# A change to a kernel

A Trainium2 kernel in raw Bass. Each change is traced through the code before it is run; then its result is given, and at the end why.

## The inputs

The reference program's inputs, by name, type and shape:

~~~text
x: float32 [6250, 256]
src: int32 [200000]
dst: int32 [200000]
L0_gnn_W: float32 [512, 256]
L0_gnn_b: float32 [256]
L0_mix_W_qkv: float32 [256, 768]
L0_mix_b_qkv: float32 [768]
L0_mix_W_out: float32 [256, 256]
L0_mix_b_out: float32 [256]
L0_ffn_router_w: float32 [8, 256]
L0_ffn_w1: float32 [8, 682, 256]
L0_ffn_w2: float32 [8, 256, 682]
L0_ffn_w3: float32 [8, 682, 256]
~~~

## The kernel

This version passes the check below. Parts that the changes do not touch are left out, as marked.

~~~python
import concourse.bass as bass
from concourse import mybir
from contextlib import ExitStack
# ... lines 4 to 9 stand in the diff
ACT = mybir.ActivationFunctionType
AX = mybir.AxisListType
RMAX = bass.bass_isa.ReduceOp.max
NODES = 6250
C = 256
KC = C // P
TILES = -(-NODES // P)
NPAD = TILES * P
LAST = NODES - (TILES - 1) * P
# ... lines 19 to 28 left out
FULL = HID // P
HT_FULL = EXP * FULL
REST = HID - FULL * P
# ... lines 32 to 34 left out
BT = 4
NB = BT * P
NODE_GROUPS = -(-TILES // BT)
# ... lines 38 to 41 left out
XS = 1024.0
# ... lines 43 to 47 left out
BLOCKS = (2 * NODES + EXP * (P - 1)) // P
# ... lines 49 to 58 left out
RING = 4
# ... lines 60 to 62 left out
PER = EJ * MARKS
# ... lines 64 to 66 left out
PAIRS = P // 2
PCH = -(-TILES * PAIRS // P)
HALVES = (13, PCH - 13)
# ... lines 70 to 73 left out
XW = 2 * C + 2
# ... lines 75 to 96 left out
def tiles_in(g):
    return BT if not isinstance(g, int) else min(BT, TILES - BT * g)
def gnn_mix_moe(nc, x, srcT, dstT, dst_rows, Wg, bg, Wq, Wk, WvT, bq, bk, bv, Wo, bo, rwT, wT, outT):
    with ExitStack() as ctx:
        def sem(name):
            return ctx.enter_context(nc.semaphore(name))
        def sems(name, n):
            return [sem(f"{name}_{i}") for i in range(n)]
        def dram(name, shape, dt=F32):
            return nc.dram_tensor(name, shape, dt).ap()
        XH = dram("xn_split", (NPAD, 2 * C), F16)
# ... lines 108 to 110 left out
        WD = dram("w_split", (EXP * P, WEXP), F16)
        MARK = dram("edge_marks", (P, PER))
        EDGES_AT = dram("edge_windows", (STARTS, P), I32)
        def at(name, shape, dt, where):
            return nc.alloc_sbuf_tensor_at(name, shape, dt, offset=origin + where)
        origin = (nc.sbuf_base + 31) // 32 * 32
        ctx.enter_context(nc.sbuf_tensor("arena", [P, 213760 // 4], F32))
        wexp = at("wexp", [P, EXP, WEXP], F16, 0)
# ... lines 119 to 125 stand in the diff
        found = at("found", [P, PCH * P], I32, 54784)
        rng_t = at("ranges", [P, 560], F32, 70080)
        wsp = at("wsp", [P, 2, 2 * 2 * HID], F16, 22016)
        adj = at("adj", [P, 2, TILES, P], F16, 34112)
        count = at("count", [P, P + AD, 2], F16, 59200)
        hot = at("hot", [P, 2, OH // 2, P + AD, 2], F16, 62816)
        key_b = at("key_b", [P, PCH * P], F16, 73248)
        key_a = at("key_a", [P, PCH * P], F16, 73248 + 6400)
        xres = at("xres", [P, TILES, XW], F16, 86048)
        GROUP = EXP * 2 * WEXP
        xt = at("xt", [P, 2, BT, C], F32, GROUP)
        xnt = at("xnt", [P, 2, BT, C], F32, GROUP + 8192)
        neigh = at("neigh", [P, 2, BT, C], F32, GROUP + 16384)
        query = at("query", [P, BT, C], F32, GROUP + 24576)
        turned = at("turned", [P, BT, C], F32, GROUP + 28672)
        graph = at("graph", [P, BT, C], F32, GROUP + 32768)
        x2 = at("x2", [P, BT, C], F32, GROUP + 36864)
        xrow = at("xrow", [P, 2, BT, XROW], F16, GROUP + 40960)
# ... lines 144 to 162 left out
        FIXED = GROUP + 50688
# ... lines 164 to 171 left out
        ident = at("ident", [P, P], F32, FIXED + 13376)
        ident_h = at("ident_h", [P, P], F16, FIXED + 13888)
        before = at("before", [P, P], F32, FIXED + 14144)
# ... lines 175 to 177 left out
        SMALL = FIXED + 16512
# ... lines 179 to 192 left out
        gts = at("gts", [EXP, P], F32, SMALL + 3904)
        one = at("one", [P, 1], F32, SMALL + 4416)
# ... lines 195 to 198 left out
        pstart = at("pstart", [P, PCH], I32, SMALL + 8864)
# ... lines 200 to 216 left out
        two = at("two", [P, 2, BT], F32, SMALL + 6528)
        expf = at("expf", [P, BLOCKS], F32, SMALL + 6560)
        expi = at("expi", [P, BLOCKS], I32, SMALL + 7008)
        rowi = at("rowi", [P, BLOCKS], I32, SMALL + 7456)
        padi = at("padi", [P, EXP], I32, SMALL + 7904)
        gsel = at("gsel", [P, 2, EXP + 1], F32, SMALL + 7936)
        blk = at("blk", [P, BLOCKS], F32, SMALL + 8032)
        cnt = at("cnt", [P, 8 * EXP], F32, SMALL + 8480)
        cmp_ = at("cmp", [P, EXP, BLOCKS], F32, GROUP + 32768)
        jump = at("jump", [P, EXP, BLOCKS], F32, GROUP + 36864)
        def tiles4(a):
# ... lines 228 to 234 stand in the diff
        gflat = xnt[:, :, :, :].rearrange("p a t c -> p (a t c)")
        wvt_s = gflat[:, 0:512].rearrange("p (k c) -> p k c", c=C)
# ... lines 237 to 242 stand in the diff
        drow = drow_t[:, :, :]
        kidx, dmin, dmax = rng[:, 0:EJ], rng[:, 20:20 + EJ], rng[:, 40:40 + EJ]
        ra, rb = by_tile_t[:, 0, :, :], by_tile_t[:, 1, :, :]
        rloc, rall = rng[:, 100:100 + 2 * TILES], rng[:, 200:200 + 2 * TILES]
        run = [rng[:, 300 + 64 * i:300 + 64 * i + TILES] for i in range(2)]
        bank = [ctx.enter_context(nc.psum_tensor(f"bank{i}", [P, 512], F32)) for i in range(8)]
        PQ, PT, AG, AB = bank[0:2], bank[2:4], (bank[5], bank[4]), bank[6:8]
        PR = PQ[1]
        H1, H3, HTP, XTP, YP = bank[0:2], bank[2:4], bank[4:6], bank[6], bank[7]
# ... lines 252 to 254 left out
        s_x = sems("s_x", BT)
        s_xst = sems("s_xst", 2)
        s_w = sems("s_w", 4)
        s_wk = sem("s_wk")
        s_srcs = sem("s_srcs")
        s_mst = sem("s_mst")
# ... lines 261 to 267 stand in the diff
        s_raw = sems("s_raw", 4)
        s_wst = sems("s_wst", 2)
        s_wl = sems("s_wl", EXP)
        s_x1st = sems("s_x1st", 2)
        s_scat = sems("s_scat", 2)
        s_fill = sem("s_fill")
        s_xb = sems("s_xb", RING)
        s_acc = sem("s_acc")
        s_sum = sems("s_sum", 4)
        s_out = sems("s_out", 2)
# ... lines 278 to 289 left out
        s_lnh = sem("s_lnh")
        s_lnl = sem("s_lnl")
# ... lines 292 to 298 left out
        s_k4 = sem("s_k4")
        s_kx = sem("s_kx")
# ... lines 301 to 308 left out
        s_ready = sem("s_ready")
# ... lines 310 to 314 left out
        s_pidx = sem("s_pidx")
        s_pstart = sem("s_pstart")
# ... lines 317 to 356 left out
        s_h = sems("s_h", 2)
        s_sig = sems("s_sig", 2)
        s_hid = sems("s_hid", 2)
        s_htp = sems("s_htp", 2)
        s_hi = sems("s_hi", 2)
        s_lo = sems("s_lo", 2)
# ... lines 363 to 365 left out
        s_outs = sems("s_outs", 2)
# ... lines 367 to 370 left out
        def rows_of(t, first, n):
            return t[ds(first * P, n * P), :].rearrange("(t p) c -> p t c", p=P)
# ... lines 373 to 387 left out
        def pairs(n):
            return [(i, range(2 * i, min(2 * i + 2, n))) for i in range((n + 1) // 2)]
# ... lines 390 to 397 left out
        def key_tiles(r):
            half, which = divmod(r - 2, 2)
            tiles = ((mine_a, mine_b), (late_a, late_b))[half][which]
            return tiles, (key_a, key_b)[which], HALVES[0] * P * half, HALVES[half]
        def first_pass(step):
            for s in range(NODE_GROUPS + 2):
                step(s, s % BT, {i: tiles_in(s + i) if 0 <= s + i < NODE_GROUPS else 0 for i in range(-2, 3)})
# ... lines 405 to 420 left out
        def _(sp):
            def load_group(g, k):
                if not (isinstance(g, int) and g < BT):
                    sp.wait_ge(s_kx, BT * (g - BT) + BT)
                    sp.sem_inc(s_sp, 1)
                    sp.wait_ge(s_lnl, g - BT + 1)
                sp.dma_start(xin[k], rows_of(x, BT * g, BT)).then_inc(s_x[k], 16)
# ... lines 428 to 433 left out
            for dst_, src_ in ((wk_s[:, :, :], Wk.rearrange("(k p) c -> p k c", p=P)), (bk_b[:, :], bk.broadcast_to((P, C)))):
# ... lines 435 to 449 left out
            for k in range(SPARE):
                sp.dma_start(XD[EXP * REGION + k * P:EXP * REGION + (k + 1) * P, :], padrow[:, :].bitcast(I32)).then_inc(s_fill, 16)
# ... lines 452 to 460 stand in the diff
                    if c < 3 * LOADS:
                        load_weights(c)
                if sizes[2] and s >= 2:
                    load_group(s + 2, (k + 2) % BT)
                if s == 3:
                    sp.wait_ge(s_mark, 1)
                    sp.dma_start(MARK, mark[:, :]).then_inc(s_mst, 16)
                if s == 4:
                    sp.wait_ge(s_comb, 1)
                    sp.dma_start(comb[0:P - 1, EJ * P:EJ * P + P], comb[1:P, 0:P]).then_inc(s_halo, 16)
                    sp.wait_ge(s_halo, 16)
                    to = EDGES_AT.rearrange("(p i) e -> p i e", i=PER)
                    windows = bass.AP(comb[:, :].tensor, comb[:, :].offset, [[EJ * P + P, P], [EDGE, PER], [1, P]])
                    for i in range(0, PER, PER // 4):
                        sp.dma_start(to[:, i:i + PER // 4, :], windows[:, i:i + PER // 4, :]).then_inc(s_est, 16)
            first_pass(step)
            def load_nodes(g, par):
                n = tiles_in(g)
                if not isinstance(g, int) or g > 1:
# ... lines 480 to 484 left out
                sp.dma_start(xt[:, par, 0:n, :], rows_of(x, BT * g, n)).then_inc(s_tile[par], 16)
                sp.dma_start(xnt[:, par, 0:n, :], rows_of(XT, BT * g, n)).then_inc(s_tile[par], 16)
            def load_raw(c):
# ... lines 488 to 500 left out
                else:
                    sp.wait_ge(s_wz, 1)
                    for e in range(EXP):
                        for to, n, t, p in rest_pieces(e):
                            sp.dma_start(raw(c)[to:to + n, e, :], wT[2, p:p + n, t * C:(t + 1) * C]).then_inc(s_raw[c % 4], 16)
            def store_split(c):
                sp.wait_ge(s_wlo, c + 1)
                sp.sem_inc(s_sp, 1)
                to = WD.rearrange("(e p) j -> p e j", p=P)
                if c < 2 * KC * EXP // 2:
# ... lines 511 to 513 left out
                    sp.dma_start(to[:, e:e + 2, first:first + 2 * HID],
                                 wsp[:, c % 2, :].rearrange("p (e j) -> p e j", j=2 * HID)).then_inc(s_wst[c % 2], 16)
                elif c < CHUNKS - 1:
                    e = c - 2 * KC * EXP // 2
                    sp.dma_start(to[:, e, W1W3:WEXP].rearrange("p (h j) -> p h j", h=2)[:, :, 0:FULL * C],
                                 wsp[:, c % 2, 0:2 * FULL * C].rearrange("p (h j) -> p h j", h=2)).then_inc(s_wst[c % 2], 16)
                else:
# ... lines 521 to 530 stand in the diff
            sp.wait_ge(s_wvo, 1)
            load_nodes(0, 0)
# ... lines 533 to 542 left out
            def node_group(g, par, sums):
# ... lines 544 to 546 left out
                sp.dma_start(rows_of(ACC, BT * g, n), xt[:, par, 0:n, :]).then_inc(s_x1st[par], 16)
                if not (isinstance(g, int) and g + 2 >= NODE_GROUPS):
# ... lines 549 to 554 left out
            for e in range(STORED + 1):
                sp.wait_ge(s_wl[e], 16)
                sp.sem_inc(s_ready, 1)
            for par in range(2):
                sp.wait_ge(s_x1st[par], 16 * ((NODE_GROUPS + 1 - par) // 2))
                sp.wait_ge(s_scat[par], 2 * 16 * sum(tiles_in(g) for g in range(par, NODE_GROUPS, 2)))
# ... lines 561 to 566 left out
            for e in range(STORED + 1, EXP):
                sp.wait_ge(s_wl[e], 16)
                sp.sem_inc(s_ready, 1)
# ... lines 570 to 577 left out
            sp.wait_ge(s_acc, 16 * BLOCKS)
            def load_sums(g):
# ... lines 580 to 582 left out
                sp.dma_start(sums_in[:, g // 2 % 2, g % 2, 0:n, :], rows_of(ACC, BT * g, n)).then_inc(s_sum[g % 4], 16)
# ... lines 584 to 596 left out
        def _(pool):
# ... lines 598 to 605 left out
            pool.memset(one[:, :], 1.0).then_inc(s_const, 1)
            pool.memset(gts[:, :], 1.0).then_inc(s_const, 1)
            pool.memset(erow[:, 2 * C:2 * C + 2], 1.0).then_inc(s_const, 1)
            pool.memset(padrow[:, 0:ID_AT], 0.0).then_inc(s_const, 1)
            pool.memset(padrow[:, ID_AT + 2:XROW], 0.0).then_inc(s_const, 1)
# ... lines 611 to 616 stand in the diff
            pool.memset(before[:, :], 1.0).then_inc(s_ident, 1)
            pool.wait_ge(s_ident, 3)
            pool.affine_select(out=ident[:, :], in_=ident[:, :], compare_op=ALU.not_equal, fill=1.0,
# ... lines 620 to 622 left out
            pool.iota(nodeid[:, :], [[P, BT * NODE_GROUPS]], base=0, channel_multiplier=1).then_inc(s_const, 1)
            pool.iota(offs8[:, :], [[REGION, EXP]], base=0, channel_multiplier=0, allow_small_or_imprecise_dtypes=True)\
                .then_inc(s_const, 1)
            pool.iota(blk[:, :], [[1, BLOCKS]], base=0, channel_multiplier=0, allow_small_or_imprecise_dtypes=True)\
# ... lines 627 to 630 left out
            def gather_extra(t):
# ... lines 632 to 634 left out
                with pool.If(n > 0):
                    with pool.Fori(0, n) as i:
# ... lines 637 to 643 left out
                        pool.indirect_dma_start(erow[:, 0:2 * C], None, XH,
                                                bass.IndirectOffsetOnAxis(ap=esrc[:, 0:1], axis=0)).then_inc(s_xr, 16)
            def scatter(g, par):
                pool.wait_ge(s_slot, g + 1)
                pool.sem_inc(s_pool, 1)
                for q in range(tiles_in(g)):
                    rows_ = LAST if isinstance(g, int) and BT * g + q == TILES - 1 else P
                    for k in range(2):
                        pool.indirect_dma_start(XD, bass.IndirectOffsetOnAxis(ap=sloti[0:rows_, par, k, q:q + 1], axis=0),
                                                xrow[0:rows_, par, q, :].bitcast(I32), None).then_inc(s_scat[par], 16)
# ... lines 654 to 669 stand in the diff
            pool.wait_ge(s_round_out, ROUNDS)
            pool.iota(count[:, 0:P, :], [[1, P], [0, 2]], base=0, channel_multiplier=0, allow_small_or_imprecise_dtypes=True)\
                .then_inc(s_const, 1)
            pool.iota(count[:, P:P + AD, :], [[1, AD], [0, 2]], base=0, channel_multiplier=0, allow_small_or_imprecise_dtypes=True)\
# ... lines 674 to 682 stand in the diff
                for q in range(sums // GI):
                    gather_extra(BT * (g + 1) + q)
                scatter(g, par)
            node_groups(pool, node_group)
            def block_(i, k):
# ... lines 688 to 692 left out
                pool.indirect_dma_start(ACC, bass.IndirectOffsetOnAxis(ap=xb[:, k, ID_AT:ID_AT + 2].bitcast(I32), axis=0),
# ... lines 694 to 696 left out
        def _(act):
            def round_out(s, r):
                a, b_ = round_banks(s)
                act.wait_ge(s_round, r + 1)
                if r == 0:
                    act.activation(src_rows[:, 0:4 * P], a[:, :], ACT.Copy)
                    last = act.activation(src_rows[:, 4 * P:8 * P], b_[:, :], ACT.Copy)
# ... lines 704 to 707 left out
                else:
                    _, keys, first, n = key_tiles(r)
                    act.activation(keys[:, first:first + 8 * P], a[:, :].bitcast(F16), ACT.Copy)
                    last = act.activation(keys[:, first + 8 * P:first + n * P], b_[:, :].bitcast(F16)[:, 0:(n - 8) * P], ACT.Copy)
                    if r == ROUNDS - 1:
                        last = act.activation(held[:, 2:3], b_[:, 400:401], ACT.Copy)
                last.then_inc(s_round_out, 1)
            def adjacency(t, q, i):
                act.wait_ge(s_used, GI * t + i + 3)
                if i == 0 and not (isinstance(t, int) and t < 2):
                    act.wait_ge(s_agg, t - 1)
                for j in range(2):
                    first = 2 * OH * i + OH * j
                    last = act.activation(adj[:, q % 2, :, first:first + OH],
                                          AB[j][:, 0:OH * TILES].rearrange("p (d a) -> p a d", a=TILES), ACT.Copy)
                last.then_inc(s_adj, 1)
            def step(s, k, sizes):
                if n := sizes[0]:
                    h = k % 2
                    act.wait_ge(s_lnr, s + 1)
                    for i in range(n):
                        last = act.activation(xin[k][:, i, :], xin[k][:, i, :], ACT.Identity,
                                              scale=sc[:, 16 + 8 * h + i:17 + 8 * h + i],
# ... lines 731 to 744 stand in the diff
                if n := sizes[0]:
                    act.wait_ge(s_lnt, s + 1)
                    if not (isinstance(s, int) and s < 2):
                        act.wait_ge(s_kp, 2 * (s - 2) + 2)
                    for i, tiles in pairs(n):
                        m = len(tiles)
                        last = act.activation(xtb[h][:, 2 * i:2 * i + m, :].rearrange("p t c -> p (t c)"),
                                              bank[2 + 2 * h + i][:, 0:m * C], ACT.Copy)
                    last.then_inc(s_lnc, 1)
                if n := sizes[-1]:
                    o = BT * ((k - 1) % 2)
                    for i, tiles in pairs(n):
# ... lines 757 to 762 stand in the diff
                        last.then_inc(s_k2, 1)
                if s in ROUND_AT:
                    round_out(s, ROUND_AT.index(s))
            first_pass(step)
            act.wait_ge(s_wvo, 1)
            act.activation(wvo[:, :, :].rearrange("p k c -> p (k c)"), bank[2][:, :], ACT.Copy).then_inc(s_wvc, 1)
            def split_high(c):
                act.wait_ge(s_raw[c % 4], chunk_count(c))
                if c >= 2:
                    act.wait_ge(s_wst[c % 2], 16 * (c // 2))
                if c == CHUNKS - 1:
# ... lines 774 to 781 stand in the diff
            act.wait_ge(s_cst, 1)
            for k in range(STEPS):
# ... lines 784 to 787 left out
            def node_group(g, par, sums):
                n = tiles_in(g)
                for k in range(STEPS):
                    q, i = divmod(k, GI)
                    t = BT * (g + 1) + q + 1
                    if k < sums and not (isinstance(t, int) and t >= TILES):
                        adjacency(t, q + 1, i)
                    for j, tiles in halves_of(n):
                        both = slice(tiles[0], tiles[-1] + 1)
                        a, b_ = tiles[0], tiles[-1]
                        if k == 2 + 2 * j:
                            act.wait_ge(s_neigh_psum, 2 * g + j + 1)
                            act.activation(turned[:, both, :], PT[j][:, 0:len(tiles) * C].rearrange("p (t c) -> p t c", c=C), ACT.Copy)\
# ... lines 801 to 822 left out
                        if k == 22 + j:
                            act.wait_ge(s_stat, g + 1)
                            for m in tiles:
                                act.activation(x2[:, m, :], xt[:, par, m, :], ACT.Identity,
                                               scale=st[:, 16 + m:17 + m], bias=st[:, 20 + m:21 + m])
# ... lines 828 to 832 left out
                    if k == 24:
                        if not isinstance(g, int) or g > 1:
                            act.wait_ge(s_scat[par], 2 * BT * 8 * (g - par))
                        act.activation(xrow[:, par, 0:n, 0:C], x2[:, 0:n, :], ACT.Copy, scale=XS).then_inc(s_high, 1)
# ... lines 837 to 843 left out
            def silu(i, a):
# ... lines 845 to 848 left out
                act.activation(sig[:, o:m], H1[a][:, 0:m - o], ACT.Silu, scale=cst[:, 3:4]).then_inc(s_sig[a], 1)
            def high(i, k, a):
                act.wait_ge(s_htp[a], i + 1)
                act.activation(hh[:, k % 2, 0, 3 * a:3 * a + 3, :], HTP[a][:, 0:HALF].rearrange("p (t n) -> p t n", n=P),
                               ACT.Copy).then_inc(s_hi[a], 1)
            def turn_input(i, k):
                act.wait_ge(s_xtp, i + 1)
                act.activation(xbt[:, k % 2, :], XTP[:, 0:C].bitcast(F16), ACT.Copy).then_inc(s_xt, 1)
# ... lines 857 to 868 left out
            for g in range(NODE_GROUPS):
# ... lines 870 to 873 left out
                act.activation(outs[:, g % 2, 0, 0:n], bank[2 * (g % 2)][:, 0:n], ACT.Copy).then_inc(s_outs[0], 1)
        @block.tensor
        def _(pe):
# ... lines 877 to 879 left out
            def open_sum(bank_):
                pe.matmul(bank_[:, :], padrow[:, 0:P], padrow[:, 0:2 * C],
                          start=True, stop=False, skip_group_check=True)
# ... lines 883 to 891 left out
            def gather_sum(t, q, i, extra):
# ... lines 893 to 903 left out
                if i == 0:
                    with pe.If(extra > 0):
                        n = pe.value_load(tab[0:1, 1, ds(t, 1)], min_val=0, max_val=ET)
                        with pe.If(n > 0):
                            done = pe.value_load(tab[0:1, 2, ds(t, 1)], min_val=0, max_val=ET * TILES)
                            with pe.Fori(0, n) as k:
                                pe.wait_ge(s_xr, (done + k) * 16 + 16)
                                pe.wait_ge(s_xh, done + k + 1)
                                pe.matmul(A[:, 0:C], ehot[:, :], erow[:, 0:C], start=False, stop=False,
                                          skip_group_check=True)
                                pe.matmul(A[:, 0:C + 1], ehot[:, :], erow[:, C:2 * C + 1], start=False, stop=False,
                                          skip_group_check=True).then_inc(s_xd, 1)
            def round_(s, r):
# ... lines 917 to 923 left out
                if r < 2:
                    columns = src_f[:, :].rearrange("p (q j) -> p j q", j=EJ)
                    for j in range(8 * r, 8 if r == 0 else EJ):
                        to = (a, b_)[j % 8 // 4]
# ... lines 928 to 930 left out
                else:
                    tiles, _, _, n = key_tiles(r)
                    for j in range(n):
                        to = (a, b_)[j // 8][:, :].bitcast(F16)
# ... lines 935 to 939 left out
            def step(s, k, sizes):
                if n := sizes[0]:
                    h = k % 2
                    if s >= 2:
                        pe.wait_ge(s_lnc, s - 1)
                    if rounds_before(s):
                        pe.wait_ge(s_round_out, rounds_before(s))
                    pe.wait_ge(s_lnx, s + 1)
                    for i in range(n):
                        for c in range(KC):
                            o = (i % 2) * C + c * P
                            last = pe.transpose(bank[2 + 2 * h + i // 2][:, o:o + P],
                                                xin[k][:, i, c * P:(c + 1) * P], ident[:, :])
                    last.then_inc(s_lnt, 1)
                if n := sizes[-1]:
                    pe.wait_ge(s_lnc, s)
                    for i, tiles in pairs(n):
                        if not (isinstance(s, int) and s < 2):
                            pe.wait_ge(s_k2, 2 * (s - 2) + i + 1)
                        for m in tiles:
                            o = bank[6 + i][:, (m % 2) * C:(m % 2) * C + C]
# ... lines 961 to 967 stand in the diff
                        pe.wait_ge(s_round_out, rounds_before(s))
                    round_(s, ROUND_AT.index(s))
                if n := sizes[-2]:
                    for i, tiles in pairs(n):
# ... lines 972 to 994 stand in the diff
            pe.wait_ge(s_round_out, ROUNDS)
            for k in range(KC):
                for d in range(KC):
                    pe.matmul(bank[2][:, k * C:(k + 1) * C], wvt_s[:, d, k * P:(k + 1) * P], wo_s[:, d, :],
                              start=(d == 0), stop=(d == KC - 1))
            for d in range(KC):
                last = pe.matmul(bank[3][:, 0:C], bvr[:, d, :], wo_s[:, d, :], start=(d == 0), stop=(d == KC - 1))
# ... lines 1002 to 1006 left out
            for k in range(KC):
                for d in range(KC):
# ... lines 1009 to 1016 stand in the diff
                if q == 1:
# ... lines 1018 to 1021 left out
            def half(q):
                return slice((q % 2) * C, (q % 2) * C + C)
            def node_group(g, par, sums):
                n = tiles_in(g)
                for k in range(STEPS):
                    q, i = divmod(k, GI)
                    t = BT * (g + 1) + q
                    if k < sums:
                        if not (isinstance(t, int) and t + 1 >= TILES):
# ... lines 1031 to 1105 left out
                    if k == 30:
                        pe.wait_ge(s_mask, g + 1)
                        rows_ = LAST if isinstance(g, int) and g == NODE_GROUPS - 1 else P
# ... lines 1109 to 1117 left out
            def turn_input(i, k):
                pe.wait_ge(s_xb[k % RING], 4 * (i - k % RING) + 16 if not isinstance(i, int) else 16 * (i // RING) + 16)
# ... lines 1120 to 1136 left out
            def turn_hidden(i, a):
# ... lines 1138 to 1140 left out
                for j in range(3):
                    last = pe.transpose(HTP[a][:, j * P:(j + 1) * P], hid[:, (3 * a + j) * P:(3 * a + j + 1) * P], ident[:, :])
                last.then_inc(s_htp[a], 1)
            def second(i, k, e):
                for a in range(2):
                    pe.wait_ge(s_lo[a], i + 1)
                if some(i):
                    pe.wait_ge(s_y, i)
                for j in range(KT):
                    rows_ = P if j < FULL else REST
                    for n, (h, w) in enumerate(((0, 0), (0, 1), (1, 0))):
                        f = last_weight(w, j)
                        last = pe.matmul(YP[:, 0:C], hh[0:rows_, k % 2, h, j, :],
                                         wexp[0:rows_, ds(e, 1), f:f + C].rearrange("p e j -> p (e j)"),
                                         start=(j == 0 and n == 0), stop=(j == KT - 1 and n == 2))
                last.then_inc(s_yp, 1)
# ... lines 1157 to 1169 stand in the diff
                    turn_input(i + 1, k + 1)
# ... lines 1171 to 1180 stand in the diff
                pe.wait_ge(s_sum[g % 4], 16 * (g // 4) + 16)
                if g >= 2:
                    for c in range(KC):
                        pe.wait_ge(s_outs[c], g - 1)
                for c in range(KC):
                    for q in range(n):
                        last = pe.transpose(bank[2 * (g % 2) + c][:, q * P:(q + 1) * P],
                                            sums_in[:, g // 2 % 2, g % 2, q, c * P:(c + 1) * P], ident[:, :])
                last.then_inc(s_turn, 1)
        @block.vector
        def _(dve):
            def link(_=None):
                dve.drain()
# ... lines 1194 to 1209 left out
            def ranges():
# ... lines 1211 to 1221 left out
                kk = kidx[:, None, :].broadcast_to(by_tile)
# ... lines 1223 to 1241 left out
            def node_scales(g, k, n):
                h = k % 2
                dve.wait_ge(s_x[k], 16 * (g // BT) + 16 if isinstance(g, int) else BT * (g - k) + 16)
                if not (isinstance(g, int) and g < 2):
# ... lines 1246 to 1248 left out
                for m in range(n):
                    dve.bn_stats(sts[:, m, :], xin[k][:, m, :])
# ... lines 1251 to 1258 left out
                dve.tensor_tensor(t, mv[:, 0:n, 0], y, ALU.mult)
                link()
# ... lines 1261 to 1268 stand in the diff
                    dve.wait_ge(s_k2, 2 * g + i + 1)
                    a, b_ = tiles[0], tiles[-1] + 1
# ... lines 1271 to 1274 left out
                    for m in tiles:
                        last = dve.tensor_scalar(key2[o + m], key2[o + m], sc[:, 4 + m:5 + m], None, ALU.mult)
                    last.then_inc(s_k2n, 1)
            def greatest(c, m):
                dve.wait_ge(s_w[m], 16 * (c // 4) + 16 if isinstance(c, int) else 4 * (c - m) + 16)
                dve.tensor_reduce(wmx[:, ds(c, 1)], wst[:, m * LCOL:(m + 1) * LCOL], AX.X, ALU.max, apply_absolute_value=True).then_inc(s_wm, 1)
            def centre(weights, cols):
                for i, wgt in enumerate(weights):
# ... lines 1283 to 1286 left out
                for i, wgt in enumerate(weights):
                    dve.tensor_scalar(wgt, wgt, cols[:, 3 + i:4 + i], None, ALU.subtract)
# ... lines 1289 to 1311 left out
            def step(s, k, sizes):
                loads = not isinstance(s, int) or 2 * s < 3 * LOADS
                if loads:
                    greatest(2 * s, 2 * k % 4)
                if sizes[-2]:
                    key_divide(s - 2, k, sizes[-2])
                if loads:
                    greatest(2 * s + 1, (2 * k + 1) % 4)
                if sizes[0]:
                    node_low(s, k, sizes[0])
                if sizes[1]:
                    node_scales(s + 1, (k + 1) % BT, sizes[1])
                if s == 1:
                    ranges()
                if s == 4:
                    edge_words()
                    first_marks()
                if s == 7:
# ... lines 1330 to 1336 stand in the diff
            def halves():
                return [(0, HALVES[0]), (HALVES[0], HALVES[1])]
# ... lines 1339 to 1349 left out
            def first_marks():
# ... lines 1351 to 1359 left out
                dve.drain().then_inc(s_pidx, 1)
            def window_starts():
                dve.wait_ge(s_marks, 16 * PCH)
# ... lines 1363 to 1372 left out
                dve.tensor_copy(pstart[:, :], pgrp[:, :])
                dve.drain().then_inc(s_pstart, 1)
# ... lines 1375 to 1383 stand in the diff
                dve.tensor_scalar(a.bitcast(I32), words, 13, None, ALU.logical_shift_right)
                link()
                dve.tensor_tensor(b_.rearrange("p (c s) -> p c s", s=P), a.bitcast(I32).rearrange("p (c s) -> p c s", s=P),
                                  pair0[:, c:c + n, None].broadcast_to(by_pair), ALU.subtract)
# ... lines 1388 to 1394 left out
                dve.tensor_scalar(b_, to_a[:, :], (AD - 1) / 2, None, ALU.subtract)
# ... lines 1396 to 1401 left out
                dve.tensor_reduce(held[:, half:half + 1], b_, AX.X, ALU.add)
                dve.drain().then_inc(s_keys, 1)
            def centre_query():
                dve.wait_ge(s_wld, 16 * 9)
                centre((wq_s[:, 0, :], wq_s[:, 1, :], bq_b[:, :]), sc[:, 88:94])
                for k in range(KC):
                    dve.tensor_scalar(bvr[:, k, :], ident[:, :], 0.0, bv_s[:, k:k + 1], ALU.mult, ALU.add)
# ... lines 1409 to 1417 left out
            node_scales(0, 0, BT)
            dve.wait_ge(s_wk, 32)
# ... lines 1420 to 1425 stand in the diff
            dve.drain().then_inc(s_nloc, 1)
            def weight_scales():
# ... lines 1428 to 1461 left out
            def neighbours(t, q, par):
# ... lines 1463 to 1468 left out
                dve.tensor_scalar(neigh[:, par, q, :], A[:, 0:C], sc[:, 35:36], 1.0 / XS, ALU.mult, ALU.mult)\
                    .then_inc(s_nei, 1)
            def split_low(c):
# ... lines 1472 to 1474 left out
                dve.scalar_tensor_tensor(out=low, in0=raw(c), scalar=cst[:, n:n + 1], in1=high,
                                         op0=ALU.mult, op1=ALU.subtract).then_inc(s_wlo, 1)
# ... lines 1477 to 1484 left out
            one_hots(1, 0)
# ... lines 1486 to 1491 stand in the diff
            rsqrt(sc[:, 8:10], sc[:, 4:6], sc[:, 12:14])
            dve.tensor_tensor(sc[:, 4:6], sc[:, 4:6], sc[:, 8:10], ALU.mult)
# ... lines 1494 to 1499 left out
            dve.tensor_copy(sbv, bank[3][:, 0:C])
# ... lines 1501 to 1503 left out
            for k in range(KC):
                dve.scalar_tensor_tensor(out=mix[:, k, :], in0=sbv, scalar=sc[:, k:k + 1],
                                         in1=bank[4][:, k * C:(k + 1) * C], op0=ALU.mult, op1=ALU.add)
# ... lines 1507 to 1521 left out
            def node_group(g, par, sums):
                n = tiles_in(g)
                bt = (P, n, EXP)
                for k in range(STEPS):
# ... lines 1526 to 1628 left out
                    if k == 29:
# ... lines 1630 to 1640 left out
                        for q_ in range(n):
                            link()
                            to = tally[:, q_ + 1, :] if q_ + 1 < n else total[:, :]
# ... lines 1644 to 1715 left out
            def low(i, k, a):
                dve.wait_ge(s_hi[a], i + 1)
                dve.tensor_tensor(hh[:, k % 2, 1, 3 * a:3 * a + 3, :], HTP[a][:, 0:HALF].rearrange("p (t n) -> p t n", n=P),
                                  hh[:, k % 2, 0, 3 * a:3 * a + 3, :], ALU.subtract).then_inc(s_lo[a], 1)
# ... lines 1720 to 1741 left out
            for g in range(NODE_GROUPS):
# ... lines 1743 to 1746 left out
                dve.tensor_copy(outs[:, g % 2, 1, 0:n], bank[2 * (g % 2) + 1][:, 0:n]).then_inc(s_outs[1], 1)
# ... lines 1748 to 1784 left out
~~~

## The check

Each version is built for the chip and then run in the instruction-level simulator with its race detector on. The run must end, and the outputs must be finite and agree with the reference within bounds. A version can fail by a data race, a semaphore race, a deadlock, NaN or inf, wrong values, a read of memory that it has not written, or a refusal by the build. The simulator fills memory that was never written with NaN and refuses most reads of bytes that still belong to an earlier tile. The race detector takes semaphore waits and drains, with what follows from them, as order. Queue order serves between TensorE's matmuls and transposes, except in the row-tile case below; on another engine it does not order a compute instruction's write after an earlier compute instruction's read, whatever the distance. It also counts as data races, when nothing orders them, two engines on one PSUM bank and 32-partition quadrant, reads included; two matmuls from different row tiles of one tiling mode into one bank and quadrant; and two Pool instructions in which different Q7 cores both read or both write the same 16 partitions, the cores being counted from each operand's start partition. A wait on an engine's compute instruction covers its earlier compute instructions. Most reads of SBUF or PSUM bytes last written under another tensor's name are refused, padding included.

## Change 1, to the kernel above

~~~diff
--- before.py
+++ after.py
@@ -4,6 +4,7 @@
 P = 128
 F32 = mybir.dt.float32
 F16 = mybir.dt.float16
+BF16 = mybir.dt.bfloat16
 I32 = mybir.dt.int32
 U32 = mybir.dt.uint32
 ALU = mybir.AluOpType
@@ -119,7 +120,12 @@
         wst = at("wst", [P, 4 * LCOL], F32, 0)
         xin_t = at("xin", [P, BT, BT, C], F32, 22016)
         xtb_t = at("xtb", [P, 2, BT, C], F32, 38400)
-        xhb_t = at("xhb", [P, 2, BT, 2 * C], F16, 46592)
+        part_hi = at("part_hi", [P, C], BF16, 38400)
+        part_mid = at("part_mid", [P, C], BF16, 38912)
+        part_low = at("part_low", [P, C], BF16, 39424)
+        part_rest = at("part_rest", [P, C], F32, 39936)
+        bias3 = at("bias3", [P, C], BF16, 72352)
+        ones3 = at("ones3", [P, P], BF16, 72864)
         drow_t = at("drow", [P, EJ, P], I32, 54784)
         by_tile_t = at("by_tile", [P, 2, TILES, EJ], F32, 61440)
         marks = at("marks", [P, PCH, PER], F32, 54784)
@@ -228,7 +234,6 @@
             return a.rearrange("p (t c) -> p t c", c=C)
         xin = [xin_t[:, i, :, :] for i in range(BT)]
         xtb = [xtb_t[:, i, :, :] for i in range(2)]
-        xhb = [xhb_t[:, i, :, :] for i in range(2)]
         key2 = [xt[:, i // BT, i % BT, :] for i in range(2 * BT)]
         key4 = [x2[:, i, :] for i in range(BT)]
         wk_s, bk_b = mix, co_b
@@ -237,6 +242,8 @@
         wo_s = gflat[:, 512:1024].rearrange("p (k c) -> p k c", c=C)
         bv_s = gflat[:, 1024:1024 + KC]
         bvr = gflat[:, 1040:1040 + KC * P].rearrange("p (k c) -> p k c", c=P)
+        sum2 = query[:, 2:4, :].rearrange("p k c -> p (k c)")
+        sum4 = gflat[:, 1296:1296 + 2 * C]
         kxs = query[:, 0:2, :]
         sbv, bo_b = query[:, 2, :], query[:, 3, :]
         rng = rng_t[:, :]
@@ -261,7 +268,10 @@
         s_halo = sem("s_halo")
         s_est = sem("s_est")
         s_marks = sem("s_marks")
-        s_found = sem("s_found")
+        s_found = sems("s_found", 2)
+        s_xhst = sem("s_xhst")
+        s_ksum = sem("s_ksum")
+        s_knorm = sem("s_knorm")
         s_tile = sems("s_tile", 2)
         s_xi = sem("s_xi")
         s_xr = sem("s_xr")
@@ -452,9 +462,6 @@
             sp.dma_start(ACC[NPAD:NPAD + P, :], padrow[:, 0:2 * C].bitcast(F32)).then_inc(s_fill, 16)
             def step(s, k, sizes):
                 if n := sizes[0]:
-                    sp.wait_ge(s_lnl, s + 1)
-                    sp.dma_start(rows_of(XH, BT * s, n), xhb[k % 2][:, 0:n, :]).then_inc(s_xst[k % 2], 16)
-                    sp.dma_start(xres[:, BT * s:BT * s + n, 0:2 * C], xhb[k % 2][:, 0:n, :]).then_inc(s_xst[k % 2], 16)
                     sp.wait_ge(s_lnc, s + 1)
                     sp.dma_start(rows_of(XT, BT * s, n), xtb[k % 2][:, 0:n, :]).then_inc(s_xst[k % 2], 16)
                 for c in (2 * s + 4, 2 * s + 5):
@@ -521,10 +528,10 @@
                     for h, part in enumerate(split(c)):
                         first = last_weight(h, FULL)
                         sp.dma_start(to[:, :, first:first + C], part).then_inc(s_wst[c % 2], 16)
-            sp.wait_ge(s_kx, TILES)
+            sp.wait_ge(s_knorm, 1)
             sp.dma_start(bo_b, bo.broadcast_to((P, C))).then_inc(s_bo, 16)
-            sp.wait_ge(s_xst[0], 48 * 7)
-            sp.wait_ge(s_xst[1], 48 * 6)
+            sp.wait_ge(s_xst[0], 16 * 7)
+            sp.wait_ge(s_xst[1], 16 * 6)
             sp.wait_ge(s_nloc, 1)
             for c in range(3):
                 load_raw(c)
@@ -611,6 +618,7 @@
             pool.iota(padrow[:, ID_AT:ID_AT + 2].bitcast(I32), [[1, 1]], base=NPAD, channel_multiplier=1).then_inc(s_const, 1)
             pool.iota(pair0[:, :], [[2 * P, PCH]], base=0, channel_multiplier=2, allow_small_or_imprecise_dtypes=True)\
                 .then_inc(s_const, 1)
+            pool.memset(ones3[:, :], 1.0)
             pool.memset(xres[:, :, 2 * C:XW], 1.0).then_inc(s_const, 1)
             pool.memset(ident[:, :], 0.0).then_inc(s_ident, 1)
             pool.memset(ones[:, :], 1.0).then_inc(s_ident, 1)
@@ -654,16 +662,42 @@
             pool.wait_ge(s_srcs, 16)
             pool.memset(src_f[:, ETW:EJ * P], 0.0)
             pool.tensor_copy(src_f[:, 0:ETW], src_i[:, :]).then_inc(s_src_f, 1)
-            pool.wait_ge(s_pidx, 1)
-            pool.wait_ge(s_mst, 16)
-            for c in range(PCH):
+            def gather_marks(c):
                 pool.indirect_dma_start(marks[:, c, :], None, MARK, bass.IndirectOffsetOnAxis(ap=pidx[:, c:c + 1], axis=0))\
                     .then_inc(s_marks, 16)
-            pool.wait_ge(s_pstart, 1)
-            pool.wait_ge(s_est, 16 * 4)
-            for c in range(PCH):
+            def gather_windows(c, half):
                 pool.indirect_dma_start(found[:, c * P:(c + 1) * P], None, EDGES_AT,
-                                        bass.IndirectOffsetOnAxis(ap=pstart[:, c:c + 1], axis=0)).then_inc(s_found, 16)
+                                        bass.IndirectOffsetOnAxis(ap=pstart[:, c:c + 1], axis=0)).then_inc(s_found[half], 16)
+            def add_keys(g, k, n):
+                for i, tiles in pairs(n):
+                    pool.wait_ge(s_ksum, 2 * g + i + 1)
+                    pool.wait_ge(s_k4, 2 * g + i + 1)
+                    rows_ = P if n == BT else LAST
+                    m = len(tiles) * C
+                    o = BT * (k % 2) + 2 * i
+                    two = xt[0:rows_, o // BT, o % BT:o % BT + len(tiles), :].rearrange("p t c -> p (t c)")
+                    four = x2[0:rows_, 2 * i:2 * i + len(tiles), :].rearrange("p t c -> p (t c)")
+                    for to, piece in ((sum2, two), (sum4, four)):
+                        last = pool.tensor_tensor(to[0:rows_, 0:m], to[0:rows_, 0:m], piece, ALU.add)
+                    last.then_inc(s_ksum, 1)
+            def step(s, k, sizes):
+                if sizes[-2]:
+                    add_keys(s - 2, k, sizes[-2])
+                if s == 5:
+                    pool.wait_ge(s_pidx, 1)
+                    pool.wait_ge(s_mst, 16)
+                if s in (5, 6):
+                    for c in range(HALVES[0] * (s - 5), HALVES[0] if s == 5 else PCH):
+                        gather_marks(c)
+                if s == 8:
+                    pool.wait_ge(s_pstart, 1)
+                    pool.wait_ge(s_est, 16 * 4)
+                if s in (8, 9):
+                    for c in range(HALVES[0] * (s - 8), HALVES[0] if s == 8 else PCH):
+                        gather_windows(c, s - 8)
+            pool.memset(sum2, 0.0)
+            pool.memset(sum4, 0.0).then_inc(s_ksum, 1)
+            first_pass(step)
             pool.wait_ge(s_keys, 2)
             for par in range(2):
                 pool.memset(xrow[:, par, :, ID_AT + 2:XROW], 0.0).then_inc(s_const, 1)
@@ -674,9 +708,10 @@
                 .then_inc(s_const, 1)
             pool.wait_ge(s_nloc, 1)
             pool.partition_all_reduce(sc[:, 4:7], sc[:, 0:3], P, RMAX).then_inc(s_nall, 1)
-            pool.wait_ge(s_xst[0], 48 * 7)
-            pool.wait_ge(s_xst[1], 48 * 6)
+            pool.wait_ge(s_xst[0], 16 * 7)
+            pool.wait_ge(s_xst[1], 16 * 6)
             pool.wait_ge(s_tab, 1)
+            pool.wait_ge(s_xhst, 16)
             for t in range(BT):
                 gather_extra(t)
             def node_group(g, par, sums):
@@ -731,14 +766,14 @@
                                               bias=sc[:, 20 + 8 * h + i:21 + 8 * h + i])
                     last.then_inc(s_lnx, 1)
                     if not (isinstance(s, int) and s < 2):
-                        act.wait_ge(s_xst[h], 48 * (s // 2))
+                        act.wait_ge(s_xst[h], 16 * (s // 2))
                     act.wait_ge(s_lnx, s + 1)
-                    act.activation(xhb[h][:, 0:n, 0:C], xin[k][:, 0:n, :], ACT.Copy, scale=XS).then_inc(s_lnh, 1)
+                    act.activation(xres[:, BT * s:BT * s + n, 0:C], xin[k][:, 0:n, :], ACT.Copy, scale=XS).then_inc(s_lnh, 1)
                 if n := sizes[-2]:
                     for i, tiles in pairs(n):
                         act.wait_ge(s_k2n, 2 * (s - 2) + i + 1)
                         if not (isinstance(s, int) and s < 3):
-                            act.wait_ge(s_kx, BT * (s - 3) + 2 * i + 2)
+                            act.wait_ge(s_ksum, 2 * (s - 3) + i + 2)
                         for m in tiles:
                             last = act.activation(key4[m], key2[BT * (k % 2) + m], ACT.Square)
                         last.then_inc(s_k4, 1)
@@ -757,6 +792,7 @@
                         act.wait_ge(s_kp, 2 * (s - 1) + i + 1)
                         if not (isinstance(s, int) and s < 3):
                             act.wait_ge(s_kx, BT * (s - 3) + 2 * i + 2)
+                            act.wait_ge(s_ksum, 2 * (s - 3) + i + 2)
                         for m in tiles:
                             last = act.activation(key2[o + m], bank[6 + i][:, (m % 2) * C:(m % 2) * C + C], ACT.Square,
                                                   accum_out=sc[:, 80 + o + m:81 + o + m])
@@ -774,8 +810,10 @@
                     act.wait_ge(s_wst[1], 16 * (CHUNKS // 2))
                 n = chunk_weight(c)
                 act.activation(split(c)[0], raw(c), ACT.Copy, scale=cst[:, n:n + 1]).then_inc(s_whi, 1)
-            act.wait_ge(s_xst[0], 48 * 7)
-            act.wait_ge(s_xst[1], 48 * 6)
+            act.wait_ge(s_lnl, NODE_GROUPS)
+            act.dma_start(rows_of(XH, 0, TILES), xres[:, :, 0:2 * C]).then_inc(s_xhst, 16)
+            act.wait_ge(s_xst[0], 16 * 7)
+            act.wait_ge(s_xst[1], 16 * 6)
             for i in range(GI):
                 adjacency(0, 0, i)
             act.wait_ge(s_kx, TILES)
@@ -961,7 +999,7 @@
                             for c in range(KC):
                                 pe.matmul(o, xtb[(k - 1) % 2][:, m, c * P:(c + 1) * P], wk_s[:, c, :],
                                           start=(c == 0), stop=False)
-                            last = pe.matmul(o, gts[0:1, :], bk_b[0:1, :], start=False, stop=True)
+                            last = pe.matmul(o, ones3[0:3, :], bias3[0:3, :], start=False, stop=True)
                         last.then_inc(s_kp, 1)
                 if s in ROUND_AT:
                     if rounds_before(s):
@@ -972,23 +1010,25 @@
                         pe.wait_ge(s_k4, 2 * (s - 2) + i + 1)
                         for m in tiles:
                             rows_ = P if n == BT else LAST
-                            k2, k4 = key2[BT * (k % 2) + m], key4[m]
+                            k2 = key2[BT * (k % 2) + m]
                             for c in range(KC):
-                                pe.matmul(bank[0][:, c * C:(c + 1) * C], xin[(k - 2) % BT][0:rows_, m, c * P:(c + 1) * P],
-                                          k2[0:rows_, :], start=False, stop=False, skip_group_check=True)
-                            for a, kk in enumerate((k2, k4)):
-                                for c in range(KC):
-                                    last = pe.matmul(bank[1][:, 2 * a + c:2 * a + c + 1], kk[0:rows_, c * P:(c + 1) * P],
-                                                     one[0:rows_, :], start=False, stop=False, skip_group_check=True)
+                                last = pe.matmul(bank[0][:, c * C:(c + 1) * C], xin[(k - 2) % BT][0:rows_, m, c * P:(c + 1) * P],
+                                                 k2[0:rows_, :], start=False, stop=False, skip_group_check=True)
                             last.then_inc(s_kx, 1)
             pe.wait_ge(s_ident, 5)
             pe.wait_ge(s_const, 12)
             pe.wait_ge(s_zero, 1)
             open_sum(bank[0])
-            open_sum(bank[1])
             pe.drain().then_inc(s_zero, 1)
             pe.wait_ge(s_ck, 1)
             first_pass(step)
+            pe.wait_ge(s_ksum, 2 * NODE_GROUPS)
+            for a, sums in enumerate((sum2, sum4)):
+                for c in range(KC):
+                    for h in range(2):
+                        last = pe.matmul(bank[1][:, 2 * a + c:2 * a + c + 1], sums[:, h * C + c * P:h * C + (c + 1) * P], one[:, :],
+                                         start=(h == 0), stop=(h == 1))
+            last.then_inc(s_knorm, 1)
             pe.wait_ge(s_cent, 1)
             pe.wait_ge(s_lnc, NODE_GROUPS)
             pe.wait_ge(s_k2, 2 * NODE_GROUPS - 1)
@@ -1009,8 +1049,7 @@
                     last = pe.matmul(bank[4][:, k * C:(k + 1) * C], kxs[:, d, k * P:(k + 1) * P], wvo[:, d, :],
                                      start=(d == 0), stop=(d == KC - 1))
             last.then_inc(s_mp, 1)
-            pe.wait_ge(s_xst[0], 48 * 7)
-            pe.wait_ge(s_xst[1], 48 * 6)
+            pe.wait_ge(s_lnl, NODE_GROUPS)
             pe.wait_ge(s_tab, 1)
             extra = pe.value_load(tab[0:1, 0, TROW - 1:TROW], min_val=0, max_val=1)
             for q in range(BT):
@@ -1157,13 +1196,20 @@
             def expert(i):
                 return pe.value_load(expi[0:1, ds(i, 1)], min_val=0, max_val=EXP - 1)
             pe.wait_ge(s_blocks, 2)
+            run = {}
             def block_(i, k):
+                if k == 0:
+                    run.clear()
+                    run[0] = expert(i)
+                    pe.wait_ge(s_ready, run[0] + 1)
                 if not some(i):
                     turn_input(0, 0)
-                e = expert(i)
-                pe.wait_ge(s_ready, e + 1)
+                e = run[k]
                 pe.wait_ge(s_xt, i + 1)
                 first(i, k, 0, e)
+                if k < RING - 1 and not (isinstance(i, int) and i == BLOCKS - 1):
+                    run[k + 1] = expert(i + 1)
+                    pe.wait_ge(s_ready, run[k + 1] + 1)
                 if some(i):
                     turn_hidden(i - 1, 1)
                 if not (isinstance(i, int) and i == BLOCKS - 1):
@@ -1171,10 +1217,10 @@
                 first(i, k, 1, e)
                 turn_hidden(i, 0)
                 if some(i):
-                    second(i - 1, k - 1, expert(i - 1))
+                    second(i - 1, k - 1, run[k - 1] if k else expert(i - 1))
             blocks(pe, block_)
             turn_hidden(BLOCKS - 1, 1)
-            second(BLOCKS - 1, BLOCKS - 1, expert(BLOCKS - 1))
+            second(BLOCKS - 1, BLOCKS - 1, run[(BLOCKS - 1) % RING])
             pe.wait_ge(s_y, BLOCKS)
             for g in range(NODE_GROUPS):
                 n = tiles_in(g)
@@ -1261,8 +1307,9 @@
                 dve.tensor_scalar(sh, t, -1.0, None, ALU.mult).then_inc(s_lnr, 1)
             def node_low(g, k, n):
                 dve.wait_ge(s_lnh, g + 1)
-                dve.scalar_tensor_tensor(out=xhb[k % 2][:, 0:n, C:2 * C], in0=xin[k][:, 0:n, :], scalar=XS,
-                                         in1=xhb[k % 2][:, 0:n, 0:C], op0=ALU.mult, op1=ALU.subtract).then_inc(s_lnl, 1)
+                tiles = slice(BT * g, BT * g + n)
+                dve.scalar_tensor_tensor(out=xres[:, tiles, C:2 * C], in0=xin[k][:, 0:n, :], scalar=XS,
+                                         in1=xres[:, tiles, 0:C], op0=ALU.mult, op1=ALU.subtract).then_inc(s_lnl, 1)
             def key_divide(g, k, n):
                 o = BT * (k % 2)
                 for i, tiles in pairs(n):
@@ -1330,7 +1377,7 @@
                     window_starts()
                 if s == 9:
                     keys(0)
-                if s == 10:
+                if s == 11:
                     keys(1)
                 if s == NODE_GROUPS:
                     centre_query()
@@ -1375,9 +1422,8 @@
             def keys(half):
                 c, n = halves()[half]
                 to_a, to_b = ((mine_a, mine_b), (late_a, late_b))[half]
-                if half == 0:
-                    dve.wait_ge(s_found, 16 * PCH)
-                    dve.wait_ge(s_est, 16 * 4)
+                dve.wait_ge(s_found[half], 16 * n)
+                dve.wait_ge(s_est, 16 * 4)
                 words = found[:, c * P:(c + n) * P]
                 a, b_ = near[:, 0:n * P], part[:, 0:n * P]
                 by_pair = (P, n, P)
@@ -1420,6 +1466,22 @@
             centre((wk_s[:, 0, :], wk_s[:, 1, :], bk_b[:, :]), sc[:, 88:94])
             dve.wait_ge(s_ident, 5)
             dve.tensor_copy(ident_h[:, :], ident[:, :])
+            link()
+            dve.tensor_copy(part_hi[:, :], bk_b[:, :])
+            link()
+            dve.tensor_tensor(part_rest[:, :], bk_b[:, :], part_hi[:, :], ALU.subtract)
+            link()
+            dve.tensor_copy(part_mid[:, :], part_rest[:, :])
+            link()
+            dve.tensor_tensor(part_rest[:, :], part_rest[:, :], part_mid[:, :], ALU.subtract)
+            link()
+            dve.tensor_copy(part_low[:, :], part_rest[:, :])
+            dve.tensor_scalar(bias3[:, :], part_hi[:, :], ident[:, 0:1], None, ALU.mult)
+            link()
+            for row, third in ((1, part_mid), (2, part_low)):
+                dve.scalar_tensor_tensor(out=bias3[:, :], in0=third[:, :], scalar=ident[:, row:row + 1], in1=bias3[:, :],
+                                         op0=ALU.mult, op1=ALU.add)
+                link()
             dve.drain().then_inc(s_ck, 1)
             first_pass(step)
             dve.tensor_reduce(sc[:, 0:3], wmx[:, :].rearrange("p (n t) -> p n t", n=3), AX.X, ALU.max)
@@ -1486,6 +1548,7 @@
             weight_scales()
             dve.wait_ge(s_kx, TILES)
             dve.tensor_copy(kxs.rearrange("p k c -> p (k c)"), bank[0][:, :]).then_inc(s_kxs, 1)
+            dve.wait_ge(s_knorm, 1)
             dve.tensor_copy(sc[:, 0:4], bank[1][:, 0:4])
             link()
             dve.tensor_scalar(sc[:, 4:6], sc[:, 2:4], TINY, None, ALU.max)
~~~

### Trace

1. Hunks in order.
- BF16 added.
- xhb (46592) is dropped; part_hi/mid/low/rest go to 38400..40960, bias3 to 72352, ones3 to 72864.
- sum2 lies over query[2:4], sum4 over xnt floats 1296..1807.
- s_found is split in two; s_xhst, s_ksum and s_knorm are new.
- SP no longer stores hi/lo, s_xst drops from 48 to 16 per group, and `s_kx` becomes `s_knorm` before bo_b.
- Pool gets ones3, add_keys and stepped gathers.
- ACT writes hi into xres and issues one XH DMA.
- PE uses a bf16 bias matmul, key-norm matmuls after the pass, and expert indices held in run.
- DVE builds bias3, writes lo into xres, and runs keys(1) at step 11.

2. Placement. drow is at 54784 and by_tile at 61440, 6656 bytes apart, so EJ = 13. rng_t ends at 70080+2240 = 72320. bias3 spans 72352..72864 and ones3 72864..73120; key_b starts at 73248. found ends at 54784+12800 = 67584. hot may reach these bytes, but one_hots runs on DVE after the pass. By then key_divide(12) has waited s_k2 >= 25, which follows s_kp of group 12 and so PE's last bias3 read. part_* share bytes with xtb. ACT first writes xtb after s_lnt, and PE starts the pass only after s_ck, which follows the drain. Closed as far as printed tensors go; lines 144 to 162 are left out.

3. Bias value and legality. Every dependent DVE operation has a `link()` before it; part_low and the first bias3 write are independent of each other. ident column r is 1 on partition r only, so rows 0, 1, 2 hold hi, mid, low. Three bf16 parts carry about 24 bits, and ones3[0:3] sums them. The stationary and moving operands are both bf16, and the output is fp32 PSUM. The unsignalled ones3 memset precedes the ident increments on Pool, and PE waits s_ident 5. Same value as before.

4. s_ksum counts. The memset gives 1. Pair i of group g waits 2g+i+1, then increments to 2g+i+2. Group 0: 1 to 3. Group 6 pair 0 waits 13. Group 12 has one pair: waits 25, makes 26 = 2*NODE_GROUPS, PE's wait. sum2's memset comes before sum4's, so the first wait covers both. All operands start at partition 0, so the Q7 cores own the same partitions throughout; neither operand is in PSUM.

5. Is key2 overwritten while Pool adds it? ACT at step s writes group s-1 over group s-3 and waits 2(s-3)+i+2, the value after that pair. At s=3, pair 0 waits 2, the end of group 0 pair 0. key4 of group s-2 replaces group s-3 under the same value; PE no longer reads key4. Reads are ordered by s_k4, which follows ACT's wait on s_k2n. The last tile uses 106 rows of 256 columns. Closed on both sides.

6. Norm matmuls. Even tiles sit in columns 0..255 of the sums, odd ones in 256..511. For each a, c the two h matmuls add columns h*256+c*128..+127 into bank[1] column 2a+c. Each pair of matmuls ends before the next start; the Trainium skill's PSUM page says `first_mm` clears bits, not data, so finished columns remain. DVE waits s_knorm before reading. bo_b's DMA over sum2 waits s_knorm; sbv is written after DVE's wait. load_nodes follows on SP, so xt and the parity-1 half of xnt are free as well.

7. Pool's step order and deadlock. Step 5 adds group 3, then waits s_pidx (DVE step 4) and s_mst (SP step 3). Steps 5 and 6 gather 13+12 marks. DVE window_starts at 7 needs them; Pool step 6 needs only s_k4 of group 4 from ACT step 6. Step 8 waits s_pstart from DVE 7 and s_est from SP 4. keys(0) waits 16*13, keys(1) 16*12, each a semaphore's whole total, so no partial count of the kind the DMA page warns of. keys(0) reads words 0..1663 while step 9 writes 1664..3199, disjoint.

8. Does moving keys(1) to step 11 block a round? ROUND_AT is left out. keys(0) completes at DVE step 9, whose node_low(9) needs ACT step 9, so round 2 cannot stand before 9 in the passing code. One round per step puts round 4 at 11 or later. DVE step 11 needs PE step 10 and ACT's work before its round_out at 11. No cycle.

9. xres directly. ACT writes columns 0..255 and raises s_lnh; DVE waits g+1 and writes 256..511. PE waits s_lnl 13 before aggregation. The XH DMA follows ACT's `s_lnl` wait; Pool waits s_xhst 16 before gather_extra. All 49 tiles are written, and NPAD = 6272 rows match. xin reuse still waits s_lnl in load_group.

10. Waits lost with the stores: s_xst no longer implies s_lnl. SP's raw loads come after s_knorm, which follows s_k4 of group 12, hence DVE step 14, after node_low(12). ACT has its own s_lnl wait before adjacency. s_xst totals are 16*7 and 16*6; at s=2 ACT waits 16, at s=12 it waits 96. Counts agree.

11. Could a wexp load overwrite xres before the XH DMA ends? Pool passes s_xhst before any scatter, and ACT at k == 24 for g > 1 waits s_scat, so the late groups follow the DMA. The exact loads are left out; every late path shown carries this order.

12. PE's experts. k==0 clears run and loads run[0]; k 0..2 load the next. second(i-1) at k=3 reads run[2], and k=0 reloads. A last block with k = (BLOCKS-1)%RING leaves its entry in run. Waiting s_ready earlier is harmless: SP's increments depend on loads and scatters, not on PE blocks. PE's `run` is local, so DVE's list stands.

13. No printed line yields a fault. The riskiest new access is Pool's read of key2/key4 against ACT's rewriting, closed by `act.wait_ge(s_ksum, 2 * (s - 3) + i + 2)`. Residual risk lies in unseen overlays at query, xnt and 38400. The forecast is a pass.

Verdict before the run: it passes the check (chance of passing: 77 in 100).

### Result

The version passed the check. It also gave the right result on a Trainium2 chip.

## Why change 1 passed

A near version failed with a data race:

~~~text
RaceCondition: Single-core race (core 0)
READ(query_74) without proper synchronization with prior op WRITE(query_74) which is Pool instruction #32, but this READ is only synchronized with Pool instructions through #23.
Prior Instruction I-1010 :  PL Memset out=[dt.float32@query_74_set+512:[[1024, 128], [1, 512]]] mode=Const constant=0 
Current Instruction I-1013 :  PL TensorTensor wait:S[s_k4]>=1 out=[dt.float32@query_74_set+512:[[1024, 128], [1, 512]]] in=[dt.float32@query_74_set+512:[[1024, 128], [1, 512]], dt.float32@xt_71_set:[[2048, 128], [1, 512]]] op=AluOpType.add 
~~~

From that version to this one:

~~~diff
--- before.py
+++ after.py
@@ -671,4 +671,5 @@
             def add_keys(g, k, n):
                 for i, tiles in pairs(n):
+                    pool.wait_ge(s_ksum, 2 * g + i + 1)
                     pool.wait_ge(s_k4, 2 * g + i + 1)
                     rows_ = P if n == BT else LAST
@@ -696,5 +697,5 @@
                         gather_windows(c, s - 8)
             pool.memset(sum2, 0.0)
-            pool.memset(sum4, 0.0)
+            pool.memset(sum4, 0.0).then_inc(s_ksum, 1)
             first_pass(step)
             pool.wait_ge(s_keys, 2)
@@ -773,5 +774,5 @@
                         act.wait_ge(s_k2n, 2 * (s - 2) + i + 1)
                         if not (isinstance(s, int) and s < 3):
-                            act.wait_ge(s_ksum, 2 * (s - 3) + i + 1)
+                            act.wait_ge(s_ksum, 2 * (s - 3) + i + 2)
                         for m in tiles:
                             last = act.activation(key4[m], key2[BT * (k % 2) + m], ACT.Square)
@@ -792,5 +793,5 @@
                         if not (isinstance(s, int) and s < 3):
                             act.wait_ge(s_kx, BT * (s - 3) + 2 * i + 2)
-                            act.wait_ge(s_ksum, 2 * (s - 3) + i + 1)
+                            act.wait_ge(s_ksum, 2 * (s - 3) + i + 2)
                         for m in tiles:
                             last = act.activation(key2[o + m], bank[6 + i][:, (m % 2) * C:(m % 2) * C + C], ACT.Square,
@@ -1022,5 +1023,5 @@
             pe.wait_ge(s_ck, 1)
             first_pass(step)
-            pe.wait_ge(s_ksum, 2 * NODE_GROUPS - 1)
+            pe.wait_ge(s_ksum, 2 * NODE_GROUPS)
             for a, sums in enumerate((sum2, sum4)):
                 for c in range(KC):
~~~

The change could most easily have broken in Pool's running sums. `sum2` and `sum4` are zeroed by two Pool memsets, then read and rewritten by `pool.tensor_tensor` for every pair of tiles. The check takes semaphore waits and drains as order and grants queue order between TensorE's matmuls and transposes, except in the row-tile case; the message above shows that Pool's queue order does not order its add after its memset, so they need a wait or an explicit drain.

The near version lacked it. Its message names a Pool Memset of `query_74` and a Pool TensorTensor that waits only `S[s_k4]>=1`. The offset +512 over 512 floats is `query[:, 2:4, :]`, that is `sum2`.

In this version `pool.memset(sum4, 0.0).then_inc(s_ksum, 1)` makes the count 1, and `pool.wait_ge(s_ksum, 2 * g + i + 1)` makes the first add wait for it. A wait on an engine's compute instruction covers its earlier compute instructions, so the `sum2` memset is covered too. Each later add waits for the previous pair's increment.

The extra increment shifts the other counts by one: ACT waits `2 * (s - 3) + i + 2` before it overwrites `key2` or `key4`, and PE waits `2 * NODE_GROUPS` = 26, which is 1 plus 25 pairs.

The trace in hindsight. Step 4 decided it: it counts the memset's increment, the self-wait and the final 26. Step 5 closes the overwrite by ACT.

Step 7 holds when recounted against the printed code. 

Steps 2, 8, 11 and 13 rest partly on left-out lines: the overlays, `ROUND_AT` and the weight loads. Step 8's "One round per step" is borne out by `if s in ROUND_AT:` with `ROUND_AT.index(s)`, which runs at most one round in a step; the step numbers themselves are not printed. The pass settles those doubts for the check, and the separate chip result was right too.

To carry over. When a change makes Pool accumulate in place in SBUF, check that a wait or an explicit drain orders each add after the initialising memset and after the previous add, and that, where the memset raises the semaphore, every other waiter's count includes the memset's increment.
